# A change to a kernel

A Trainium2 kernel in raw Bass. Each change is traced through the code before it is run; then its result is given, and at the end why.

## The inputs

From the reference program:

~~~python
kernel_name = 'mk_seq_preln_d1_jaxref_r8_93ebb0'
_drawn_inputs = setup_inputs
def setup_inputs(seed: int=0):
    np.random.seed(seed)
    _w = jnp.asarray
    def _L0_attn_setup():
        import jax, jax.numpy as jnp
        import numpy as np
        from jax import lax
        N_EMBD = 128
        N_HEAD = 16
        HEAD_DIM = N_EMBD // N_HEAD
        EPS = 1e-06
        B, T = (4, 256)
        def _feature_map(x):
            return jax.nn.elu(x) + 1.0
        key = jax.random.key(seed)
        ks = jax.random.split(key, 5)
        scale = 1.0 / np.sqrt(N_EMBD)
        return {'x': jax.random.normal(ks[0], (B, T, N_EMBD), jnp.float32), 'W_attn': jax.random.normal(ks[1], (N_EMBD, 3 * N_EMBD), jnp.float32) * scale, 'b_attn': jax.random.normal(ks[2], (3 * N_EMBD,), jnp.float32) * 0.01, 'W_proj': jax.random.normal(ks[3], (N_EMBD, N_EMBD), jnp.float32) * scale, 'b_proj': jax.random.normal(ks[4], (N_EMBD,), jnp.float32) * 0.01}
    _L0_attn_in = _L0_attn_setup()
    def _L0_ffn_setup():
        import jax, jax.numpy as jnp
        import numpy as np
        B, S, D = (4, 256, 128)
        EXP = 4
        H = EXP * D
        E = 8
        TOP_K = 2
        key = jax.random.key(seed)
        ks = jax.random.split(key, 8)
        scale1 = 1.0 / np.sqrt(D)
        scale2 = 1.0 / np.sqrt(H)
        x = jax.random.normal(ks[0], (B, S, D), dtype=jnp.float32)
        W1 = jax.random.uniform(ks[1], (E, D, H), jnp.float32, -scale1, scale1)
        b1 = jax.random.uniform(ks[2], (E, H), jnp.float32, -scale1, scale1)
        W2 = jax.random.uniform(ks[3], (E, H, D), jnp.float32, -scale2, scale2)
        b2 = jax.random.uniform(ks[4], (E, D), jnp.float32, -scale2, scale2)
        Wr = jax.random.uniform(ks[5], (D, E), jnp.float32, -scale1, scale1)
        br = jax.random.uniform(ks[6], (E,), jnp.float32, -scale1, scale1)
        return {'input_emb': x, 'W1': W1, 'b1': b1, 'W2': W2, 'b2': b2, 'Wr': Wr, 'br': br}
    _L0_ffn_in = _L0_ffn_setup()
    _d = {'L0_attn_x': _L0_attn_in['x'], 'L0_attn_W_attn': _L0_attn_in['W_attn'], 'L0_attn_b_attn': _L0_attn_in['b_attn'], 'L0_attn_W_proj': _L0_attn_in['W_proj'], 'L0_attn_b_proj': _L0_attn_in['b_proj'], 'L0_ffn_W1': _L0_ffn_in['W1'], 'L0_ffn_b1': _L0_ffn_in['b1'], 'L0_ffn_W2': _L0_ffn_in['W2'], 'L0_ffn_b2': _L0_ffn_in['b2'], 'L0_ffn_Wr': _L0_ffn_in['Wr'], 'L0_ffn_br': _L0_ffn_in['br']}
    _x0 = _d['L0_attn_x']
    _d['L0_attn_x'] = jax.random.normal(jax.random.fold_in(jax.random.key(seed), 1), (16, 256, 128), dtype=_x0.dtype)
    del _x0
    return _d
def setup_inputs(seed=0):
    import zlib
    import numpy as np
    out = dict(_drawn_inputs(seed))
    spreads = {}
    factors = {'L0_attn_b_attn': 3.594, 'L0_attn_b_proj': 3.761, 'L0_ffn_b1': 3.826, 'L0_ffn_b2': 3.225}
    for name, (base, spread) in spreads.items():
        noise = np.random.default_rng([zlib.crc32(name.encode()), seed]).standard_normal(out[name].shape)
        drawn = base * np.exp(spread * noise) if base else spread * noise
        out[name] = jnp.asarray(drawn.astype(out[name].dtype))
    for name, factor in factors.items():
        out[name] = (out[name] * factor).astype(out[name].dtype)
    return out
~~~

## The kernel

This version passes the check below. Parts that the changes do not touch are left out, as marked.

~~~python
from contextlib import ExitStack
import concourse.bass as bass
from concourse import mybir
F32 = mybir.dt.float32
F16 = mybir.dt.float16
BF16 = mybir.dt.bfloat16
I32 = mybir.dt.int32
ALU = mybir.AluOpType
ACT = mybir.ActivationFunctionType
AX = mybir.AxisListType
def block_kernel(nc, x_d, wqkv_d, bqkv_d, wproj_d, bproj_d, w1_d, b1_d, w2_d, b2_d, wr_d, br_d, out_d):
    P = 128
    SEQS, T, D = x_d.shape
    NT = SEQS * T // P
    U = SEQS
    TPU = T // P
    H, DH = 16, D // 16
    E, _, HID = w1_d.shape
    HC = HID // P
    LN_EPS, DEN_EPS = 1e-5, 1e-6
    LOADS = 4
    TPL = NT // LOADS
    UPL = TPL // TPU
    assert TPU == 2 and D == P and U == 16
    NPL = DH + 1
    PLB = 3
    KVN = DH * D
    RING = 2
    X_SCALE = 2.0 ** 4
    W_TOP = 2.0 ** 9
    H_TOP = 2.0 ** 14
    B_ROWS = 96
    AHEAD = 4
    TOP = 2
    GPB = 2
    SLOTS = GPB * P
    NBLK = TOP * NT // GPB + E - 1
    REGION = NT * P
    ROW = D + 2
    YROWS = TOP * NT * P
    GROUPS = [3, 3, 3, 2, 2, 2, 1]
    NG = len(GROUPS)
    G_U0 = [sum(GROUPS[:g]) for g in range(NG)]
    G_LAST = [G_U0[g] + GROUPS[g] - 1 for g in range(NG)]
# ... lines 45 to 47 left out
    SCATTERS = 2 * NT
    W_CHUNK = 2
    XG = 4
    Y_LOADS = 8
    TPY = NT // Y_LOADS
    xv = x_d.rearrange("s (a p) d -> p (s a) d", p=P)
    ov = out_d.rearrange("s (a p) d -> p (s a) d", p=P)
    x_rows = nc.dram_tensor("x_rows", [E * REGION + SLOTS, ROW], F32).ap()
    y_rows = nc.dram_tensor("y_rows", [YROWS + NBLK * SLOTS + 1, D], F32).ap()
    b2_parts = nc.dram_tensor("b2_parts", [3, E, D], BF16).ap()
    yv = y_rows[0:YROWS, :].rearrange("(p t c) d -> p t c d", p=P, c=TOP)
    with ExitStack() as ctx:
        def sb(name, shape, dt=F32):
            return ctx.enter_context(nc.sbuf_tensor(name, shape, dt))
        def sem(name):
            return ctx.enter_context(nc.semaphore(name))
        ps = ctx.enter_context(nc.psum_tensor("ps", [P, 8, 512], F32))
# ... lines 65 to 79 left out
        bias_qk = sb("bias_qk", [B_ROWS, TPU, 2 * D], BF16)
        bias_v = sb("bias_v", [B_ROWS, TPU, D], BF16)
        bproj = sb("bproj", [P, D])
# ... lines 83 to 89 left out
        ident = sb("ident", [P, P])
        tri = sb("tri", [P, P])
        ones = sb("ones", [P, P])
# ... lines 93 to 124 left out
        picked = sb("picked", [P, NT + NG + 1, E], F16)
        prod = sb("prod", [P, TOP, max(GROUPS) * TPU, E])
        pos_f = sb("pos_f", [P, TOP, NT])
        pos_i = sb("pos_i", [P, TOP, NT], I32)
        sc = sb("sc", [P, 24])
        wm = sb("wm", [P, 2, E])
        cnt8 = sb("cnt8", [P, 2, E])
        cnt_i = sb("cnt_i", [P, E], I32)
        t8 = sb("t8", [P, 4, 2, E])
        t1 = sb("t1", [P, 16])
        diag = sb("diag", [P, 5, NBLK])
        table_i = sb("table_i", [P, 2, NBLK], I32)
        table_f = sb("table_f", [P, 3, NBLK])
# ... lines 138 to 145 left out
        def places(region):
            at = [0]
            def place(n, dt=F32):
                words = n if dt in (F32, I32) else n // 2
                at[0] += words
                assert at[0] <= region.shape[1]
                piece = region[:, at[0] - words:at[0]]
                return piece if dt == F32 else piece.bitcast(dt)
            return place
        in_xs = places(xs[0:B_ROWS].rearrange("p b t d -> p (b t d)"))
        bias_in, bias_rest = in_xs(3 * D), in_xs(3 * D)
        in_xsT = places(xsT[0:B_ROWS].rearrange("p b t -> p (b t)"))
        bias_high, bias_mid = in_xsT(3 * D, BF16), in_xsT(3 * D, BF16)
# ... lines 159 to 169 left out
        x_in = [sem(f"x_in{g}") for g in range(LOADS)]
# ... lines 171 to 173 left out
        small_in = [sem(f"small_in{g}") for g in range(7)]
        const_done = sem("const_done")
# ... lines 176 to 179 left out
        chain = sem("chain")
        bias_done = sem("bias_done")
        xb_done = sem("xb_done")
        bn_done = sem("bn_done")
        stats_done = sem("stats_done")
        rstd_done = sem("rstd_done")
        shift_done = sem("shift_done")
        norm_done = sem("norm_done")
        xT_done = sem("xT_done")
        xT_out = sem("xT_out")
        qkv_done = sem("qkv_done")
        exp_done = sem("exp_done")
        v_done = sem("v_done")
        phi_done = sem("phi_done")
        wmax_done = sem("wmax_done")
        wall_done = sem("wall_done")
        scale_done = sem("scale_done")
        wcast_done = sem("wcast_done")
        wlo_done = sem("wlo_done")
        b1T_done = sem("b1T_done")
        b1T_out = sem("b1T_out")
        b1s_done = sem("b1s_done")
# ... lines 202 to 208 left out
        y_done = sem("y_done")
# ... lines 210 to 249 left out
        mix_half = sem("mix_half")
        mix_done = sem("mix_done")
        out_done = sem("out_done")
        block = ctx.enter_context(nc.Block())
        def tiles(t, u):
            return t[:, u * TPU:(u + 1) * TPU]
        def tiles_of(g):
            return slice(G_U0[g] * TPU, (G_LAST[g] + 1) * TPU)
        def group_tiles(g):
            return GROUPS[g] * TPU
        def slots_of(g):
            first = G_U0[g] * TPU + g
            return slice(first, first + group_tiles(g) + 1)
        def turns_before(g):
            return sum(2 if n > 2 else 1 for n in GROUPS[:g])
        def scattered_by(n, c):
            return 16 * len(range(c, n, TOP))
        @block.sync
        def _(sp):
            for g in range(LOADS):
                sp.dma_start(x[:, g * TPL:(g + 1) * TPL, :], xv[:, g * TPL:(g + 1) * TPL, :]).then_inc(x_in[g], 16)
            sp.dma_start(wf[:, 0, :].rearrange("p (e h) -> p e h", e=E), w1_d.rearrange("e d h -> d e h")).then_inc(w1_in, 16)
            sp.dma_start(wf[:, 1, :].rearrange("p (e c d) -> p e c d", e=E, c=HC),
                         w2_d.rearrange("e (c p) d -> p e c d", p=P)).then_inc(w2_in, 16)
            sp.wait_ge(empty_done, 1)
            for e in range(E + 1):
                sp.dma_start(x_rows[e * REGION:e * REGION + SLOTS, :].rearrange("(p g) w -> p g w", g=GPB),
                             empty[:, :, :]).then_inc(empty_out, 16)
            sp.wait_ge(b2_done, 1)
            sp.dma_start(b2_parts.rearrange("r e d -> e r d"), b2hml[:, :, :]).then_inc(b2_in, 16)
            sp.wait_ge(b2_in, 16)
            sp.dma_start(b2p[:, :, :], b2_parts).then_inc(b2_in, 16)
            sp.wait_ge(table_done, 2)
            for c in range(TOP):
                sp.wait_ge(x_scattered[c], 16 * NT)
            regs = [sp.alloc_register(name=f"row{j}") for j in range(XG)]
            for n in range(NBLK):
                b = n % XG
                sp.load(regs[b:b + 1], table_i[0:1, 0, n:n + 1])
                row = sp.snap(regs[b], min_val=0, max_val=E * REGION)
                if n >= XG:
                    sp.wait_ge(turn_done, n - XG + 1)
                    sp.wait_ge(yid_done, n - XG + 1)
                sp.dma_start(xg_w[:, b, :], x_rows[bass.ds(row, SLOTS), :].rearrange("(p g) w -> p (g w)", g=GPB)
                             ).then_inc(loaded[b], 16)
            for b in range(XG):
                sp.wait_ge(y_scattered[b], 16 * GPB * len(range(b, NBLK, XG)))
            for g in range(Y_LOADS):
                gt = slice(g * TPY, (g + 1) * TPY)
                sp.dma_start(yg[:, gt], yv[:, gt]).then_inc(y_in[g], 16)
            for g in range(Y_LOADS):
                gt = slice(g * TPY, (g + 1) * TPY)
                sp.wait_ge(mix_done, g + 1)
                sp.dma_start(ov[:, gt, :], x[:, gt, :]).then_inc(out_done, 16)
            sp.wait_ge(out_done, 16 * Y_LOADS)
        @block.gpsimd
        def _(pool):
            nc.gpsimd.memset(ident[:], 0.0).then_inc(pchain, 1)
            nc.gpsimd.memset(ones[:], 1.0).then_inc(pchain, 1)
            nc.gpsimd.memset(neghalf[:], -0.5).then_inc(const_done, 1)
            nc.gpsimd.memset(neg1[:], -1.0).then_inc(const_done, 1)
            nc.gpsimd.memset(ones_b[:], 1.0).then_inc(const_done, 1)
            nc.gpsimd.memset(bias_qk[:], 0.0).then_inc(const_done, 1)
            nc.gpsimd.memset(bias_v[:], 0.0).then_inc(const_done, 1)
            pool.wait_ge(pchain, 2)
            nc.gpsimd.affine_select(out=ident[:], in_=ident[:], compare_op=ALU.not_equal, fill=1.0, base=0,
                                    pattern=[[-1, P]], channel_multiplier=1).then_inc(const_done, 1)
            nc.gpsimd.affine_select(out=tri[:], in_=ones[:], compare_op=ALU.is_ge, fill=0.0, base=0,
                                    pattern=[[1, P]], channel_multiplier=-1).then_inc(const_done, 1)
            def layer_norm_1(g):
                gt = slice(g * TPL, (g + 1) * TPL)
                pool.wait_ge(const_done, 7)
                pool.wait_ge(stats_done, g + 1)
                nc.gpsimd.tensor_tensor(rstd[:, 0, gt], lnt[:, 4, gt], neghalf[:, gt], ALU.pow).then_inc(rstd_done, 1)
                pool.wait_ge(rstd_done, g + 1)
                nc.gpsimd.tensor_tensor(shift[:, 0, gt], lnt[:, 3, gt], rstd[:, 0, gt], ALU.mult).then_inc(shift_done, 1)
            layer_norm_1(0)
            layer_norm_1(1)
            nc.gpsimd.memset(empty[:, :, :], 0.0).then_inc(empty_done, 1)
            nc.gpsimd.memset(ones3[:], 1.0).then_inc(late_done, 1)
            nc.gpsimd.memset(ones_h[:], 1.0).then_inc(late_done, 1)
            nc.gpsimd.memset(picked[:, 0, :], 0.0).then_inc(late_done, 1)
            nc.gpsimd.iota(ints[:, 0:E], [[1, E]], base=0, channel_multiplier=0).then_inc(late_done, 1)
            nc.gpsimd.iota(col_i[:], [[0, 1]], base=0, channel_multiplier=1).then_inc(late_done, 1)
            pool.wait_ge(late_done, 5)
            nc.gpsimd.tensor_copy(iota[:], ints[:, 0:E]).then_inc(late_done, 1)
            nc.gpsimd.tensor_copy(col[:], col_i[:]).then_inc(late_done, 1)
            nc.gpsimd.tensor_copy(ident_h[:], ident[:]).then_inc(late_done, 1)
            nc.gpsimd.affine_select(out=before_h[:], in_=ones_h[:], compare_op=ALU.is_ge, fill=0.0, base=-1,
                                    pattern=[[1, P]], channel_multiplier=-1).then_inc(late_done, 1)
            pool.wait_ge(late_done, 9)
            nc.gpsimd.tensor_scalar(iota8[:], iota[:], float(-E), None, ALU.add).then_inc(late_done, 1)
            nc.gpsimd.tensor_scalar(base_h[:, :, :], iota[0:1, :].unsqueeze(1).broadcast_to([1, max(GROUPS) * TPU, E]),
                                    float(REGION), None, ALU.mult).then_inc(late_done, 1)
            nc.gpsimd.iota(ints[:, :], [[TOP, NT]], base=0, channel_multiplier=TOP * NT).then_inc(late_done, 1)
            pool.wait_ge(late_done, 12)
            nc.gpsimd.tensor_copy(rows[:, :, D], ints[:, :]).then_inc(late_done, 1)
            nc.gpsimd.iota(slot_i[:, :, :], [[SLOTS, NBLK], [1, GPB]], base=0, channel_multiplier=GPB).then_inc(late_done, 1)
            pool.wait_ge(late_done, 14)
            nc.gpsimd.tensor_copy(slot_f[:, :], slot_i[:, 0, :]).then_inc(late_done, 1)
            nc.gpsimd.tensor_scalar(spare[:, :, :], slot_i[:, :, :], float(YROWS), None, ALU.add).then_inc(late_done, 1)
            def add_bproj(g):
                gt = slice(g * TPL, (g + 1) * TPL)
                pool.wait_ge(small_in[1], 16)
                pool.wait_ge(norm_done, (g + 1) * UPL)
                nc.gpsimd.tensor_tensor(x[:, gt], x[:, gt], bproj[:, :].unsqueeze(1).broadcast_to([P, TPL, D]),
                                        ALU.add).then_inc(xb_done, 1)
            layer_norm_1(2)
            add_bproj(0)
            layer_norm_1(3)
            for g in range(1, LOADS):
                add_bproj(g)
            def kv_products(u):
                pool.wait_ge(phi_done, u + 1)
                pool.wait_ge(v_done, u + 1)
                if u >= RING:
                    pool.wait_ge(pfx_done, (u - RING + 1) * TPU)
                for a in range(TPU):
                    t = u * TPU + a
                    k = qk[:, t, D:2 * D].rearrange("p (h i) -> p h i", i=DH)
                    vt = v[:, t, :].rearrange("p (h j) -> p j h", j=DH)
                    nc.gpsimd.tensor_tensor(kvt[:, u % RING, a].rearrange("p (j h i) -> p j h i", j=DH, i=DH),
                                            k.unsqueeze(1).broadcast_to([P, DH, H, DH]),
                                            vt.unsqueeze(3).broadcast_to([P, DH, H, DH]), ALU.mult).then_inc(kv_done, 1)
            def weights_low(n):
                e = n // 2
                pool.wait_ge(wcast_done, 2 * n + 2)
                if n % 2 == 0:
                    nc.gpsimd.tensor_tensor(w1l[:, e], wf[:, 0, e * HID:(e + 1) * HID], w1h[:, e], ALU.subtract).then_inc(wlo_done, 1)
                else:
                    ec = slice(e * HC, (e + 1) * HC)
                    nc.gpsimd.tensor_tensor(w2p[:, ec, 1], wf2[:, ec], w2p[:, ec, 0], ALU.subtract).then_inc(wlo_done, 1)
            def layer_norm_2(g):
                gt = tiles_of(g)
                pool.wait_ge(stats2_done, g + 1)
                nc.gpsimd.tensor_tensor(rstd[:, 1, gt], lnt[:, 4, gt], neghalf[:, gt], ALU.pow).then_inc(rstd2_done, 1)
                pool.wait_ge(rstd2_done, g + 1)
                nc.gpsimd.tensor_tensor(shift[:, 1, gt], lnt[:, 3, gt], rstd[:, 1, gt], ALU.mult).then_inc(shift2_done, 1)
            def scatter_x(n):
                t, c = n // TOP, n % TOP
                g = in_group[t // TPU]
                pool.wait_ge(pos_done, g + 1)
                pool.wait_ge(xl_done, t // TPU + 1)
                nc.gpsimd.indirect_dma_start(out=x_rows, out_offset=bass.IndirectOffsetOnAxis(ap=pos_i[:, c, t:t + 1], axis=0),
                                             in_=rows[:, t, :], in_offset=None).then_inc(x_scattered[c], 16)
            def scatters_at(s):
                ready = [n for n in range(SCATTERS) if G_LAST[in_group[n // TOP // TPU]] + 5 <= s]
                return len(ready)
            kv_products(0)
            kv_products(1)
            pool.wait_ge(wmax_done, 3)
            nc.gpsimd.partition_all_reduce(sc[:, 4:7], sc[:, 0:3], P, bass.bass_isa.ReduceOp.max).then_inc(wall_done, 1)
            pool.wait_ge(empty_out, 16 * (E + 1))
            sent, low = 0, 0
            for s in range(U):
                pool.wait_ge(step_done, s)
                if s + 2 < U:
                    kv_products(s + 2)
# ... lines 408 to 424 left out
            def scatter_y(n):
                pool.wait_ge(y_out, n + 1)
                pool.wait_ge(yid_done, n + 1)
                for g in range(GPB):
                    nc.gpsimd.indirect_dma_start(out=y_rows, in_=ysb[:, n % XG, g], in_offset=None,
                                                 out_offset=bass.IndirectOffsetOnAxis(ap=yid[:, n % XG, g:g + 1], axis=0)
                                                 ).then_inc(y_scattered[n % XG], 16)
# ... lines 432 to 434 left out
        def _(act):
            act.dma_start(bias_in[:, :], bqkv_d.partition_broadcast(B_ROWS)).then_inc(small_in[0], 16)
            act.dma_start(wqkv[:, :], wqkv_d).then_inc(wq_in, 16)
            act.dma_start(bproj[:, :], bproj_d.partition_broadcast(P)).then_inc(small_in[1], 16)
            act.dma_start(wproj[:, :], wproj_d).then_inc(small_in[2], 16)
            act.dma_start(wr[:, :], wr_d).then_inc(small_in[3], 16)
            act.dma_start(br[:, :], br_d.partition_broadcast(P)).then_inc(small_in[4], 16)
            act.dma_start(b1r[:, :], b1_d.rearrange("e (c p) -> (e c) p", p=P)).then_inc(small_in[5], 16)
            act.dma_start(b2r[:, :], b2_d).then_inc(small_in[6], 16)
            def norm(u):
                act.wait_ge(shift_done, u // UPL + 1)
                if u >= AHEAD:
                    act.wait_ge(xT_done, u - AHEAD + 1)
                for a in range(TPU):
                    t = u * TPU + a
                    ins = nc.scalar.activation(xn1[:, u % AHEAD, a], x[:, t], ACT.Identity, bias=shift[:, 0, t:t + 1],
                                               scale=rstd[:, 0, t:t + 1])
                ins.then_inc(norm_done, 1)
            def features(u):
                par = u % 2
                act.wait_ge(qkv_done, u + 1)
                if u >= 2:
                    act.wait_ge(phi_done, u - 1)
                nc.scalar.activation(e_s[:, par].rearrange("p t d -> p (t d)"), ps[:, 2 + par, :], ACT.Exp, bias=neg1[:, :]
                                     ).then_inc(exp_done, 1)
                nc.scalar.activation(tiles(v, u), ps[:, 4 + par, 0:T].rearrange("p (a d) -> p a d", a=TPU), ACT.Copy
                                     ).then_inc(v_done, 1)
# ... lines 462 to 471 left out
            def cast_weights(e):
                act.wait_ge(scale_done, 1)
                w1e = wf[:, 0, e * HID:(e + 1) * HID]
                ec = slice(e * HC, (e + 1) * HC)
                nc.scalar.activation(w1h[:, e], w1e, ACT.Copy, scale=sc[:, 12:13]).then_inc(wcast_done, 1)
                nc.scalar.activation(w1e, w1e, ACT.Copy, scale=sc[:, 12:13]).then_inc(wcast_done, 1)
                nc.scalar.activation(w2p[:, ec, 0], wf2[:, ec], ACT.Copy, scale=sc[:, 13:14]).then_inc(wcast_done, 1)
                nc.scalar.activation(wf2[:, ec], wf2[:, ec], ACT.Copy, scale=sc[:, 13:14]).then_inc(wcast_done, 1)
            def copy_yT(u):
                act.wait_ge(yT_done, u + 1)
                if u >= 2:
                    act.wait_ge(proj_done, u - 1)
                nc.scalar.activation(xT_s[:, u % 2, :], ps[:, 6, 0:T], ACT.Copy).then_inc(yT_out, 1)
            def copy_x2(u):
                act.wait_ge(proj_done, u + 1)
                nc.scalar.activation(tiles(x, u), ps[:, 7, 0:T].rearrange("p (a d) -> p a d", a=TPU), ACT.Copy).then_inc(x2_done, 1)
# ... lines 488 to 501 left out
            def copy_x2T(g):
                n = min(GROUPS[g], 2) * T
                act.wait_ge(x2T_done, turns_before(g) + 1)
                if g >= 1:
                    act.wait_ge(lg_done, g)
                nc.scalar.activation(xsT[:, 0:2, :].rearrange("p u t -> p (u t)")[:, 0:n], ps[:, 6, 0:n], ACT.Copy).then_inc(x2T_out, 1)
                if GROUPS[g] > 2:
                    act.wait_ge(x2T_done, turns_before(g) + 2)
                    nc.scalar.activation(xsT[:, 2, :], ps[:, 7, 0:T], ACT.Copy).then_inc(x2T_out, 1)
            def copy_logits(g):
                act.wait_ge(lg_done, g + 1)
                nc.scalar.activation(lg[:, tiles_of(g), :], ps[:, 7, 0:group_tiles(g) * E].rearrange("p (t e) -> p t e", e=E),
                                     ACT.Copy).then_inc(lg_out, 1)
# ... lines 515 to 534 left out
            def copy_turned(n):
                act.wait_ge(turn_done, n + 1)
                if n >= 2:
                    act.wait_ge(up_done, n - 1)
                nc.scalar.activation(xgT[:, n % 2].rearrange("p w n -> p (w n)"), ps[:, n % 2, :], ACT.Copy).then_inc(turn_out, 1)
            def hidden_high(n):
                act.wait_ge(pre_done, n + 1)
                if n >= 2:
                    act.wait_ge(down_done, n - 1)
                nc.scalar.activation(hh[:, n % 2], pre[:, n % 2], ACT.Relu).then_inc(hi_done, 1)
            def copy_y(n):
                act.wait_ge(down_done, n + 1)
                if n >= XG:
                    act.wait_ge(y_scattered[n % XG], 16 * GPB * ((n - XG) // XG + 1))
                nc.scalar.activation(ysb[:, n % XG], ps[:, 6 + n % 2, 0:GPB * D].rearrange("p (g d) -> p g d", g=GPB),
                                     ACT.Copy).then_inc(y_out, 1)
# ... lines 551 to 566 left out
        def _(dve):
            count = {"chain": 0}
            def link(ins):
                count["chain"] += 1
                ins.then_inc(chain, 1)
                dve.wait_ge(chain, count["chain"])
            def moments(t0, t1, sign):
                me, qe, mo, qo = (st[:, t0:t1, c] for c in (1, 2, 4, 5))
                l = [lnt[:, c, t0:t1] for c in range(7)]
                nc.vector.tensor_tensor(l[0], me, mo, ALU.add)
                link(nc.vector.tensor_tensor(l[1], me, mo, ALU.subtract))
                nc.vector.tensor_tensor(l[2], qe, qo, ALU.add)
                link(nc.vector.scalar_tensor_tensor(out=l[5], in0=l[1], scalar=0.25, in1=l[1], op0=ALU.mult, op1=ALU.mult))
                nc.vector.tensor_scalar(l[3], l[0], 0.5 * sign, None, ALU.mult)
                link(nc.vector.scalar_tensor_tensor(out=l[6], in0=l[2], scalar=1.0 / D, in1=l[5], op0=ALU.mult, op1=ALU.add))
            def variance(t0, t1, scale):
                return nc.vector.tensor_scalar(lnt[:, 4, t0:t1], lnt[:, 6, t0:t1], LN_EPS, scale, ALU.add, ALU.mult)
            dve.wait_ge(small_in[0], 16)
            link(nc.vector.tensor_scalar(bias_in[:, 0:2 * D], bias_in[:, 0:2 * D], 1.0, None, ALU.add))
            link(nc.vector.tensor_copy(bias_high[:, :], bias_in[:, :]))
            link(nc.vector.tensor_tensor(bias_rest[:, :], bias_in[:, :], bias_high[:, :], ALU.subtract))
            link(nc.vector.tensor_copy(bias_mid[:, :], bias_rest[:, :]))
            dve.wait_ge(const_done, 7)
            def bias_pieces(out, cols):
                n = cols.stop - cols.start
                twice = lambda a: a.unsqueeze(1).broadcast_to([1, TPU, n])
                nc.vector.tensor_copy(out[0:1], twice(bias_high[0:1, cols])).then_inc(bias_done, 1)
                nc.vector.tensor_copy(out[32:33], twice(bias_mid[32:33, cols])).then_inc(bias_done, 1)
                nc.vector.tensor_tensor(out[64:65], twice(bias_rest[64:65, cols]), twice(bias_mid[64:65, cols]),
                                        ALU.subtract).then_inc(bias_done, 1)
            bias_pieces(bias_qk, slice(0, 2 * D))
            bias_pieces(bias_v, slice(2 * D, 3 * D))
            def stats(t0, t1):
                for t in range(t0, t1):
                    nc.vector.bn_stats(st[:, t, :], x[:, t, :]).then_inc(bn_done, 1)
            def group_moments(g):
                dve.wait_ge(bn_done, (g + 1) * TPL)
                moments(g * TPL, (g + 1) * TPL, -1.0)
                variance(g * TPL, (g + 1) * TPL, 1.0).then_inc(stats_done, 1)
            def copy_xT(u):
                dve.wait_ge(xT_done, u + 1)
                if u >= 2:
                    dve.wait_ge(qkv_done, u - 1)
                nc.vector.tensor_copy(xT_s[:, u % 2, :], ps[:, u % 2, 0:T]).then_inc(xT_out, 1)
            def phi(u):
                par = u % 2
                dve.wait_ge(exp_done, u + 1)
                nc.vector.scalar_tensor_tensor(out=tiles(qk, u).rearrange("p a d -> p (a d)"),
                                               in0=e_s[:, par].rearrange("p t d -> p (t d)"), scalar=1.0,
                                               in1=ps[:, 2 + par, :], op0=ALU.min, op1=ALU.max).then_inc(phi_done, 1)
            def weights_max(e, w):
                nc.vector.tensor_reduce(wm[:, w, e:e + 1], wf[:, w, e * HID:(e + 1) * HID], AX.X, ALU.max,
                                        apply_absolute_value=True).then_inc(chain, 1)
                count["chain"] += 1
            for g in range(2):
                dve.wait_ge(x_in[g], 16)
                stats(g * TPL, (g + 1) * TPL)
                group_moments(g)
            copy_xT(0)
            copy_xT(1)
            for u in range(U):
                g = 2 + u // 4
                if g < LOADS and u % 4 < 2:
                    dve.wait_ge(x_in[g], 16)
                    stats(g * TPL + u % 4 * 4, g * TPL + u % 4 * 4 + 4)
                    if u % 4 == 1:
                        group_moments(g)
                if u + 2 < U:
                    copy_xT(u + 2)
                phi(u)
                if u >= 8:
                    w = (u - 8) // 4
                    dve.wait_ge((w1_in, w2_in)[w], 16)
                    for e in range((u - 8) % 4 * 2, (u - 8) % 4 * 2 + 2):
                        weights_max(e, w)
            dve.wait_ge(chain, count["chain"])
            for w in range(2):
                nc.vector.tensor_reduce(sc[:, w:w + 1], wm[:, w], AX.X, ALU.max).then_inc(wmax_done, 1)
            dve.wait_ge(b1T_out, 1)
            nc.vector.tensor_reduce(sc[:, 2:3], b1T[:, :], AX.X, ALU.max, apply_absolute_value=True).then_inc(wmax_done, 1)
            def scales():
                dve.wait_ge(wall_done, 1)
                i32 = lambda a, b: sc[:, a:b].bitcast(I32)
                EXPONENT = 0x7F800000
                link(nc.vector.tensor_scalar(sc[:, 8:10], sc[:, 4:6], 1e-18, None, ALU.max))
                link(nc.vector.tensor_scalar(i32(10, 12), i32(8, 10), EXPONENT, None, ALU.bitwise_and))
                link(nc.vector.scalar_tensor_tensor(out=sc[:, 14:15], in0=sc[:, 10:11], scalar=2.0 * D, in1=sc[:, 6:7],
                                                    op0=ALU.mult, op1=ALU.add))
                link(nc.vector.tensor_scalar(i32(15, 16), i32(14, 15), EXPONENT, None, ALU.bitwise_and))
                link(nc.vector.reciprocal(sc[:, 16:17], sc[:, 15:16]))
                link(nc.vector.reciprocal(sc[:, 9:10], sc[:, 11:12]))
                link(nc.vector.tensor_scalar(sc[:, 13:14], sc[:, 9:10], W_TOP, None, ALU.mult))
                link(nc.vector.tensor_scalar(sc[:, 17:18], sc[:, 16:17], H_TOP, None, ALU.mult))
                link(nc.vector.tensor_scalar(sc[:, 12:13], sc[:, 17:18], 1.0 / X_SCALE, None, ALU.mult))
                nc.vector.tensor_copy(sc[:, 18:19], sc[:, 12:13]).then_inc(scale_done, 1)
                link(nc.vector.tensor_tensor(sc[:, 19:20], sc[:, 17:18], sc[:, 13:14], ALU.mult))
                link(nc.vector.reciprocal(sc[:, 20:21], sc[:, 19:20]))
                dve.wait_ge(small_in[6], 16)
                link(nc.vector.tensor_scalar(b2s[:, :], b2r[:, :], sc[0:E, 19:20], None, ALU.mult))
                link(nc.vector.tensor_copy(b2hml[:, 0], b2s[:, :]))
                link(nc.vector.tensor_tensor(b2f[:, :], b2s[:, :], b2hml[:, 0], ALU.subtract))
                link(nc.vector.tensor_copy(b2hml[:, 1], b2f[:, :]))
                nc.vector.tensor_tensor(b2hml[:, 2], b2f[:, :], b2hml[:, 1], ALU.subtract).then_inc(b2_done, 1)
                dve.wait_ge(small_in[4], 16)
                link(nc.vector.tensor_scalar(br_s[:, :], br[:, :], X_SCALE, None, ALU.mult))
            def multiply(s, a):
                t = s * TPU + a
                dve.wait_ge(pfx_done, t + 1)
                if s >= 1:
                    dve.wait_ge(red_done, t - TPU + 1)
                q = qk[:, t, 0:D].unsqueeze(1).unsqueeze(1).broadcast_to([P, 3, PLB, D])
                nc.vector.tensor_tensor(m_s[:, a].rearrange("p (b j n) -> p b j n", b=3, j=PLB),
                                        ps[:, 3 * a:3 * a + 3, 0:PLB * D].rearrange("p b (j n) -> p b j n", j=PLB),
                                        q, ALU.mult).then_inc(m_done, 1)
            def reduce(s, a):
                dve.wait_ge(m_done, s * TPU + a + 1)
                nc.vector.tensor_reduce(nd[:, s % 2, a, :], m_s[:, a].rearrange("p (n i) -> p n i", i=DH), AX.X,
                                        ALU.add).then_inc(red_done, 1)
# ... lines 685 to 694 left out
            def statistics(u):
                dve.wait_ge(x2_done, u + 1)
                for a in range(TPU):
                    t = u * TPU + a
                    nc.vector.bn_stats(st[:, t, :], x[:, t, :]).then_inc(bn2_done, 1)
            def moments_2(g):
                gt = tiles_of(g)
                dve.wait_ge(bn2_done, gt.stop)
                moments(gt.start, gt.stop, -1.0)
                variance(gt.start, gt.stop, 1.0 / X_SCALE ** 2).then_inc(stats2_done, 1)
            def split_low(g):
                for u in range(G_U0[g], G_LAST[g] + 1):
                    dve.wait_ge(xh_done, u + 1)
                    nc.vector.tensor_tensor(tiles(rows_h, u)[:, :, D:2 * D], xs[:, u % 4], tiles(rows_h, u)[:, :, 0:D],
                                            ALU.subtract).then_inc(xl_done, 1)
            def choose(g):
# ... lines 711 to 715 left out
                def top(values, best, where, onehot):
                    link(nc.vector.tensor_reduce(best, values, AX.X, ALU.max))
                    link(nc.vector.tensor_tensor(scratch, values, over_e(best), ALU.is_equal))
                    link(nc.vector.tensor_tensor(r8[:, 2, 0:n, :], iota_t, scratch, ALU.mult))
                    link(nc.vector.tensor_reduce(where, r8[:, 2, 0:n, :], AX.X, ALU.min))
                    link(nc.vector.tensor_tensor(onehot, iota_t, over_e(where), ALU.is_equal))
# ... lines 722 to 729 left out
                with nc.allow_low_precision(reason="counts of at most 32 tiles, exact in fp16"):
                    nc.vector.tensor_reduce(picked[:, mine.stop, :], picked[:, mine, :].rearrange("p t e -> p e t"), AX.X,
                                            ALU.add).then_inc(picked_done, 1)
            def positions(g):
                gt = tiles_of(g)
                n = group_tiles(g)
                dve.wait_ge(rank_done, g + 1)
                rank = ps[:, 7, T:T + n * E].rearrange("p (t e) -> p t e", e=E)
                ins = nc.vector.tensor_tensor(prod[:, :, 0:n, :], hot[:, :, gt, :], rank.unsqueeze(1).broadcast_to([P, TOP, n, E]),
                                              ALU.mult)
                ins.then_inc(rank_out, 1)
                dve.wait_ge(rank_out, g + 1)
                link(nc.vector.tensor_reduce(pos_f[:, :, gt], prod[:, :, 0:n, :], AX.X, ALU.add))
                nc.vector.tensor_copy(pos_i[:, :, gt], pos_f[:, :, gt]).then_inc(pos_done, 1)
            dve.wait_ge(late_done, 16)
            for s in range(U):
                for a in range(TPU):
                    multiply(s, a)
                if s >= 1:
                    statistics(s - 1)
                reduce(s, 0)
                reduce(s, 1)
                quotient(s)
                if s == 0:
                    scales()
# ... lines 755 to 825 left out
            PER = 13
# ... lines 827 to 838 left out
            def hidden_low(n):
                dve.wait_ge(hi_done, n + 1)
                if n >= 2:
                    dve.wait_ge(down_done, n - 1)
                nc.vector.scalar_tensor_tensor(out=hl[:, n % 2], in0=pre[:, n % 2], scalar=0.0, in1=hh[:, n % 2],
                                               op0=ALU.max, op1=ALU.subtract).then_inc(lo_done, 1)
            def y_rows_of(n):
                dve.wait_ge(loaded[n % XG], 16 * (n // XG + 1))
                if n >= XG:
                    dve.wait_ge(y_scattered[n % XG], 16 * GPB * ((n - XG) // XG + 1))
                link(nc.vector.scalar_tensor_tensor(out=ytok[:, n % 2, :], in0=xg[:, n % XG, :, D + 1], scalar=table_f[:, 0, n:n + 1],
                                                    in1=xg[:, n % XG, :, D], op0=ALU.not_equal, op1=ALU.add))
                nc.vector.tensor_tensor(yid[:, n % XG, :], ytok[:, n % 2, :], aside[:, n, :], ALU.max).then_inc(yid_done, 1)
# ... lines 852 to 861 left out
            def mix(g):
                gt = slice(g * TPY, (g + 1) * TPY)
                dve.wait_ge(y_in[g], 16)
                for t in range(gt.start, gt.stop):
                    nc.vector.scalar_tensor_tensor(out=x[:, t], in0=yg[:, t, 1], scalar=r1[:, 7, t:t + 1], in1=x[:, t],
                                                   op0=ALU.mult, op1=ALU.add).then_inc(mix_half, 1)
                dve.wait_ge(mix_half, gt.stop)
                dve.wait_ge(first_done, gt.stop)
                nc.vector.tensor_tensor(x[:, gt], x[:, gt], yg[:, gt, 0], ALU.add).then_inc(mix_done, 1)
# ... lines 871 to 873 left out
        def _(pe):
            pe.wait_ge(const_done, 7)
            def turn_x(u):
                pe.wait_ge(norm_done, u + 1)
                if u >= 2:
                    pe.wait_ge(xT_out, u - 1)
                for a in range(TPU):
                    ins = nc.tensor.transpose(ps[:, u % 2, a * P:(a + 1) * P], xn1[:, u % AHEAD, a], ident[:, :])
                ins.then_inc(xT_done, 1)
# ... lines 883 to 910 left out
            def prefix(u, a):
                pe.wait_ge(kv_done, u * TPU + a + 1)
                if u >= 1:
                    pe.wait_ge(m_done, (u - 1) * TPU + a + 1)
                kv = [kvt[:, u % RING, b, :] for b in range(TPU)]
                k = [qk[:, u * TPU + b, D:2 * D] for b in range(TPU)]
                for g in range(3):
                    n = PLB * D if g < 2 else 2 * D
                    o = ps[:, 3 * a + g, 0:n]
                    cols = slice(g * PLB * D, g * PLB * D + n)
                    if a == 1:
                        nc.tensor.matmul(o, ones[:, :], kv[0][:, cols], start=True, stop=False)
                    nc.tensor.matmul(o, tri[:, :], kv[a][:, cols], start=(a == 0), stop=True)
                o = ps[:, 3 * a + 2, 2 * D:3 * D]
                if a == 1:
                    nc.tensor.matmul(o, ones[:, :], k[0], start=True, stop=False)
                nc.tensor.matmul(o, tri[:, :], k[a], start=(a == 0), stop=True).then_inc(pfx_done, 1)
            def turn_y(u):
                pe.wait_ge(y_done, u + 1)
                if u >= 1:
                    pe.wait_ge(yT_out, u)
                for a in range(TPU):
                    ins = nc.tensor.transpose(ps[:, 6, a * P:(a + 1) * P], y_s[:, u % 2, a], ident[:, :])
                ins.then_inc(yT_done, 1)
            def proj(u):
                if u >= 1:
                    pe.wait_ge(x2_done, u)
                o = ps[:, 7, 0:T]
                nc.tensor.matmul(o, ident[:, :], tiles(x, u).rearrange("p a d -> p (a d)"), start=True, stop=False)
                pe.wait_ge(yT_out, u + 1)
                for a in range(TPU):
                    ins = nc.tensor.matmul(ps[:, 7, a * P:(a + 1) * P], xT_s[:, u % 2, a * P:(a + 1) * P], wproj[:, :],
                                           start=False, stop=(a == TPU - 1))
                ins.then_inc(proj_done, 1)
            def turn_x2(g, bank, first, n, spaced):
                for i in range(n):
                    u = first + i
                    pe.wait_ge(xs_done, u + 1)
                    for a in range(TPU):
                        at = (i * TPU + a) * P
                        ins = nc.tensor.transpose(ps[:, bank, at:at + P], xs[:, u % 4, a], ident[:, :])
                ins.then_inc(x2T_done, 1)
            def ranked_by(s):
                return len([g for g in range(NG) if G_LAST[g] + 5 <= s]) if s < U else NG - 3 if s == U else NG - 2
            def turn_group(g):
                pe.wait_ge(yT_out, min(G_LAST[g] + 3, U))
                turn_x2(g, 6, G_U0[g], min(GROUPS[g], 2), 0)
                if GROUPS[g] > 2:
                    pe.wait_ge(x2_done, min(G_LAST[g] + 3, U))
                    if ranked_by(G_LAST[g] + 3):
                        pe.wait_ge(rank_out, ranked_by(G_LAST[g] + 3))
                    turn_x2(g, 7, G_U0[g] + 2, 1, 0)
# ... lines 963 to 987 left out
                ins.then_inc(rank_done, 1)
            pe.wait_ge(xT_out, U)
            pe.wait_ge(phi_done, U)
            pe.wait_ge(v_done, U)
            pe.wait_ge(b1T_out, 1)
            pe.wait_ge(small_in[2], 16)
            pe.wait_ge(xb_done, LOADS)
            prefix(0, 0)
            prefix(0, 1)
            for s in range(U):
                if s + 1 < U:
                    prefix(s + 1, 0)
                if s - 5 in ended_by:
                    ranks(ended_by[s - 5])
                if s - 3 in ended_by:
# ... lines 1003 to 1027 left out
            PER = 8
# ... lines 1029 to 1074 left out
            def load_experts(n):
                mine = regs[n // PER % 2][0:min(PER, NBLK - n)]
                pe.load(mine, table_i[0:1, 1, n:n + len(mine)])
                for j, reg in enumerate(mine):
                    experts[n + j] = reg
# ... lines 1080 to 1091 left out
_INS = ['L0_attn_x', 'L0_attn_W_attn', 'L0_attn_b_attn', 'L0_attn_W_proj', 'L0_attn_b_proj', 'L0_ffn_W1', 'L0_ffn_b1',
        'L0_ffn_W2', 'L0_ffn_b2', 'L0_ffn_Wr', 'L0_ffn_br']
def kernel(**inputs):
# ... lines 1095 to 1100 left out
    for name in _INS:
        a = _np.ascontiguousarray(inputs[name])
        arrays[f"in_{name}_dram"] = a
        args.append(nc.dram_tensor(f"in_{name}_dram", a.shape, _mybir.dt.from_np(a.dtype), kind="ExternalInput").ap())
    out = nc.dram_tensor("out_dram", inputs['L0_attn_x'].shape, F32, kind="ExternalOutput").ap()
# ... lines 1106 to 1109 left out
~~~

## The check

Each version is built for the chip and then run in the instruction-level simulator with its race detector on. The run must end, and the outputs must be finite and agree with the reference within bounds. A version can fail by a data race, a semaphore race, a deadlock, NaN or inf, wrong values, a read of memory that it has not written, or a refusal by the build. The simulator fills memory that was never written with NaN and refuses most reads of bytes that still belong to an earlier tile.

## Change 1, to the kernel above

~~~diff
--- before.py
+++ after.py
@@ -18,9 +18,9 @@
     E, _, HID = w1_d.shape
     HC = HID // P
     LN_EPS, DEN_EPS = 1e-5, 1e-6
-    LOADS = 4
-    TPL = NT // LOADS
-    UPL = TPL // TPU
+    LN_TILES = [0, 2, 8, 16, 24, 32]
+    LOADS = len(LN_TILES) - 1
+    TPB = 8
     assert TPU == 2 and D == P and U == 16
     NPL = DH + 1
     PLB = 3
@@ -128,6 +128,7 @@
         pos_i = sb("pos_i", [P, TOP, NT], I32)
         sc = sb("sc", [P, 24])
         wm = sb("wm", [P, 2, E])
+        max3 = sb("max3", [3, 4])
         cnt8 = sb("cnt8", [P, 2, E])
         cnt_i = sb("cnt_i", [P, E], I32)
         t8 = sb("t8", [P, 4, 2, E])
@@ -192,6 +193,8 @@
         v_done = sem("v_done")
         phi_done = sem("phi_done")
         wmax_done = sem("wmax_done")
+        maxT_done = sem("maxT_done")
+        max3_done = sem("max3_done")
         wall_done = sem("wall_done")
         scale_done = sem("scale_done")
         wcast_done = sem("wcast_done")
@@ -253,6 +256,7 @@
         block = ctx.enter_context(nc.Block())
         def tiles(t, u):
             return t[:, u * TPU:(u + 1) * TPU]
+        loaded_with = [g for g in range(LOADS) for _ in range(LN_TILES[g], LN_TILES[g + 1], TPU)]
         def tiles_of(g):
             return slice(G_U0[g] * TPU, (G_LAST[g] + 1) * TPU)
         def group_tiles(g):
@@ -267,7 +271,8 @@
         @block.sync
         def _(sp):
             for g in range(LOADS):
-                sp.dma_start(x[:, g * TPL:(g + 1) * TPL, :], xv[:, g * TPL:(g + 1) * TPL, :]).then_inc(x_in[g], 16)
+                gt = slice(LN_TILES[g], LN_TILES[g + 1])
+                sp.dma_start(x[:, gt, :], xv[:, gt, :]).then_inc(x_in[g], 16)
             sp.dma_start(wf[:, 0, :].rearrange("p (e h) -> p e h", e=E), w1_d.rearrange("e d h -> d e h")).then_inc(w1_in, 16)
             sp.dma_start(wf[:, 1, :].rearrange("p (e c d) -> p e c d", e=E, c=HC),
                          w2_d.rearrange("e (c p) d -> p e c d", p=P)).then_inc(w2_in, 16)
@@ -317,7 +322,7 @@
             nc.gpsimd.affine_select(out=tri[:], in_=ones[:], compare_op=ALU.is_ge, fill=0.0, base=0,
                                     pattern=[[1, P]], channel_multiplier=-1).then_inc(const_done, 1)
             def layer_norm_1(g):
-                gt = slice(g * TPL, (g + 1) * TPL)
+                gt = slice(LN_TILES[g], LN_TILES[g + 1])
                 pool.wait_ge(const_done, 7)
                 pool.wait_ge(stats_done, g + 1)
                 nc.gpsimd.tensor_tensor(rstd[:, 0, gt], lnt[:, 4, gt], neghalf[:, gt], ALU.pow).then_inc(rstd_done, 1)
@@ -325,6 +330,7 @@
                 nc.gpsimd.tensor_tensor(shift[:, 0, gt], lnt[:, 3, gt], rstd[:, 0, gt], ALU.mult).then_inc(shift_done, 1)
             layer_norm_1(0)
             layer_norm_1(1)
+            layer_norm_1(2)
             nc.gpsimd.memset(empty[:, :, :], 0.0).then_inc(empty_done, 1)
             nc.gpsimd.memset(ones3[:], 1.0).then_inc(late_done, 1)
             nc.gpsimd.memset(ones_h[:], 1.0).then_inc(late_done, 1)
@@ -349,16 +355,11 @@
             nc.gpsimd.tensor_copy(slot_f[:, :], slot_i[:, 0, :]).then_inc(late_done, 1)
             nc.gpsimd.tensor_scalar(spare[:, :, :], slot_i[:, :, :], float(YROWS), None, ALU.add).then_inc(late_done, 1)
             def add_bproj(g):
-                gt = slice(g * TPL, (g + 1) * TPL)
+                gt = slice(g * TPB, (g + 1) * TPB)
                 pool.wait_ge(small_in[1], 16)
-                pool.wait_ge(norm_done, (g + 1) * UPL)
-                nc.gpsimd.tensor_tensor(x[:, gt], x[:, gt], bproj[:, :].unsqueeze(1).broadcast_to([P, TPL, D]),
+                pool.wait_ge(norm_done, (g + 1) * TPB // TPU)
+                nc.gpsimd.tensor_tensor(x[:, gt], x[:, gt], bproj[:, :].unsqueeze(1).broadcast_to([P, TPB, D]),
                                         ALU.add).then_inc(xb_done, 1)
-            layer_norm_1(2)
-            add_bproj(0)
-            layer_norm_1(3)
-            for g in range(1, LOADS):
-                add_bproj(g)
             def kv_products(u):
                 pool.wait_ge(phi_done, u + 1)
                 pool.wait_ge(v_done, u + 1)
@@ -395,10 +396,14 @@
             def scatters_at(s):
                 ready = [n for n in range(SCATTERS) if G_LAST[in_group[n // TOP // TPU]] + 5 <= s]
                 return len(ready)
+            layer_norm_1(3)
+            add_bproj(0)
+            layer_norm_1(4)
             kv_products(0)
             kv_products(1)
-            pool.wait_ge(wmax_done, 3)
-            nc.gpsimd.partition_all_reduce(sc[:, 4:7], sc[:, 0:3], P, bass.bass_isa.ReduceOp.max).then_inc(wall_done, 1)
+            add_bproj(1)
+            add_bproj(2)
+            add_bproj(3)
             pool.wait_ge(empty_out, 16 * (E + 1))
             sent, low = 0, 0
             for s in range(U):
@@ -442,7 +447,7 @@
             act.dma_start(b1r[:, :], b1_d.rearrange("e (c p) -> (e c) p", p=P)).then_inc(small_in[5], 16)
             act.dma_start(b2r[:, :], b2_d).then_inc(small_in[6], 16)
             def norm(u):
-                act.wait_ge(shift_done, u // UPL + 1)
+                act.wait_ge(shift_done, loaded_with[u] + 1)
                 if u >= AHEAD:
                     act.wait_ge(xT_done, u - AHEAD + 1)
                 for a in range(TPU):
@@ -581,28 +586,13 @@
                 link(nc.vector.scalar_tensor_tensor(out=l[6], in0=l[2], scalar=1.0 / D, in1=l[5], op0=ALU.mult, op1=ALU.add))
             def variance(t0, t1, scale):
                 return nc.vector.tensor_scalar(lnt[:, 4, t0:t1], lnt[:, 6, t0:t1], LN_EPS, scale, ALU.add, ALU.mult)
-            dve.wait_ge(small_in[0], 16)
-            link(nc.vector.tensor_scalar(bias_in[:, 0:2 * D], bias_in[:, 0:2 * D], 1.0, None, ALU.add))
-            link(nc.vector.tensor_copy(bias_high[:, :], bias_in[:, :]))
-            link(nc.vector.tensor_tensor(bias_rest[:, :], bias_in[:, :], bias_high[:, :], ALU.subtract))
-            link(nc.vector.tensor_copy(bias_mid[:, :], bias_rest[:, :]))
-            dve.wait_ge(const_done, 7)
-            def bias_pieces(out, cols):
-                n = cols.stop - cols.start
-                twice = lambda a: a.unsqueeze(1).broadcast_to([1, TPU, n])
-                nc.vector.tensor_copy(out[0:1], twice(bias_high[0:1, cols])).then_inc(bias_done, 1)
-                nc.vector.tensor_copy(out[32:33], twice(bias_mid[32:33, cols])).then_inc(bias_done, 1)
-                nc.vector.tensor_tensor(out[64:65], twice(bias_rest[64:65, cols]), twice(bias_mid[64:65, cols]),
-                                        ALU.subtract).then_inc(bias_done, 1)
-            bias_pieces(bias_qk, slice(0, 2 * D))
-            bias_pieces(bias_v, slice(2 * D, 3 * D))
             def stats(t0, t1):
                 for t in range(t0, t1):
                     nc.vector.bn_stats(st[:, t, :], x[:, t, :]).then_inc(bn_done, 1)
             def group_moments(g):
-                dve.wait_ge(bn_done, (g + 1) * TPL)
-                moments(g * TPL, (g + 1) * TPL, -1.0)
-                variance(g * TPL, (g + 1) * TPL, 1.0).then_inc(stats_done, 1)
+                dve.wait_ge(bn_done, LN_TILES[g + 1])
+                moments(LN_TILES[g], LN_TILES[g + 1], -1.0)
+                variance(LN_TILES[g], LN_TILES[g + 1], 1.0).then_inc(stats_done, 1)
             def copy_xT(u):
                 dve.wait_ge(xT_done, u + 1)
                 if u >= 2:
@@ -620,15 +610,33 @@
                 count["chain"] += 1
             for g in range(2):
                 dve.wait_ge(x_in[g], 16)
-                stats(g * TPL, (g + 1) * TPL)
+                stats(LN_TILES[g], LN_TILES[g + 1])
                 group_moments(g)
+            dve.wait_ge(small_in[0], 16)
+            link(nc.vector.tensor_scalar(bias_in[:, 0:2 * D], bias_in[:, 0:2 * D], 1.0, None, ALU.add))
+            link(nc.vector.tensor_copy(bias_high[:, :], bias_in[:, :]))
+            link(nc.vector.tensor_tensor(bias_rest[:, :], bias_in[:, :], bias_high[:, :], ALU.subtract))
+            link(nc.vector.tensor_copy(bias_mid[:, :], bias_rest[:, :]))
+            dve.wait_ge(const_done, 7)
+            def bias_pieces(out, cols):
+                n = cols.stop - cols.start
+                twice = lambda a: a.unsqueeze(1).broadcast_to([1, TPU, n])
+                nc.vector.tensor_copy(out[0:1], twice(bias_high[0:1, cols])).then_inc(bias_done, 1)
+                nc.vector.tensor_copy(out[32:33], twice(bias_mid[32:33, cols])).then_inc(bias_done, 1)
+                nc.vector.tensor_tensor(out[64:65], twice(bias_rest[64:65, cols]), twice(bias_mid[64:65, cols]),
+                                        ALU.subtract).then_inc(bias_done, 1)
+            bias_pieces(bias_qk, slice(0, 2 * D))
+            bias_pieces(bias_v, slice(2 * D, 3 * D))
             copy_xT(0)
             copy_xT(1)
+            dve.wait_ge(x_in[2], 16)
+            stats(LN_TILES[2], LN_TILES[3])
+            group_moments(2)
             for u in range(U):
-                g = 2 + u // 4
+                g = 3 + u // 4
                 if g < LOADS and u % 4 < 2:
                     dve.wait_ge(x_in[g], 16)
-                    stats(g * TPL + u % 4 * 4, g * TPL + u % 4 * 4 + 4)
+                    stats(LN_TILES[g] + u % 4 * 4, LN_TILES[g] + u % 4 * 4 + 4)
                     if u % 4 == 1:
                         group_moments(g)
                 if u + 2 < U:
@@ -639,13 +647,17 @@
                     dve.wait_ge((w1_in, w2_in)[w], 16)
                     for e in range((u - 8) % 4 * 2, (u - 8) % 4 * 2 + 2):
                         weights_max(e, w)
-            dve.wait_ge(chain, count["chain"])
-            for w in range(2):
-                nc.vector.tensor_reduce(sc[:, w:w + 1], wm[:, w], AX.X, ALU.max).then_inc(wmax_done, 1)
             dve.wait_ge(b1T_out, 1)
             nc.vector.tensor_reduce(sc[:, 2:3], b1T[:, :], AX.X, ALU.max, apply_absolute_value=True).then_inc(wmax_done, 1)
+            dve.wait_ge(chain, count["chain"])
+            nc.vector.tensor_reduce(sc[:, 0:2], wm[:, :, :], AX.X, ALU.max).then_inc(wmax_done, 1)
+            def maxima_over_partitions():
+                dve.wait_ge(maxT_done, 1)
+                link(nc.vector.tensor_reduce(max3[:, 0:1], ps[0:3, 6, T:T + P], AX.X, ALU.max))
+                nc.vector.tensor_scalar(max3[:, 1:4], ident[0:3, 0:3], max3[:, 0:1], None, ALU.mult).then_inc(max3_done, 1)
             def scales():
                 dve.wait_ge(wall_done, 1)
+                link(nc.vector.tensor_copy(sc[:, 4:7], ps[:, 6, T + P:T + P + 3]))
                 i32 = lambda a, b: sc[:, a:b].bitcast(I32)
                 EXPONENT = 0x7F800000
                 link(nc.vector.tensor_scalar(sc[:, 8:10], sc[:, 4:6], 1e-18, None, ALU.max))
@@ -742,6 +754,7 @@
                 link(nc.vector.tensor_reduce(pos_f[:, :, gt], prod[:, :, 0:n, :], AX.X, ALU.add))
                 nc.vector.tensor_copy(pos_i[:, :, gt], pos_f[:, :, gt]).then_inc(pos_done, 1)
             dve.wait_ge(late_done, 16)
+            maxima_over_partitions()
             for s in range(U):
                 for a in range(TPU):
                     multiply(s, a)
@@ -935,6 +948,7 @@
             def proj(u):
                 if u >= 1:
                     pe.wait_ge(x2_done, u)
+                pe.wait_ge(xb_done, u * TPU // TPB + 1)
                 o = ps[:, 7, 0:T]
                 nc.tensor.matmul(o, ident[:, :], tiles(x, u).rearrange("p a d -> p (a d)"), start=True, stop=False)
                 pe.wait_ge(yT_out, u + 1)
@@ -991,8 +1005,11 @@
             pe.wait_ge(v_done, U)
             pe.wait_ge(b1T_out, 1)
             pe.wait_ge(small_in[2], 16)
-            pe.wait_ge(xb_done, LOADS)
+            pe.wait_ge(wmax_done, 2)
+            nc.tensor.transpose(ps[0:3, 6, T:T + P], sc[:, 0:3], ident[:, :]).then_inc(maxT_done, 1)
             prefix(0, 0)
+            pe.wait_ge(max3_done, 1)
+            nc.tensor.matmul(ps[:, 6, T + P:T + P + 3], ones[0:3, :], max3[:, 1:4], start=True, stop=True).then_inc(wall_done, 1)
             prefix(0, 1)
             for s in range(U):
                 if s + 1 < U:
~~~

### Trace

1. The hunks, in order.
- Constants: `LN_TILES = [0, 2, 8, 16, 24, 32]`, `LOADS` 4 to 5, `TPB = 8`; `TPL` and `UPL` go.
- New SBUF `max3` [3, 4]; new semaphores `maxT_done`, `max3_done`; a fifth `x_in`.
- `loaded_with` maps a unit to its load group.
- sync: x loads cut by `LN_TILES`.
- gpsimd: `layer_norm_1` ranges; call (2) moves ahead of `empty`; `add_bproj` in blocks of 8 tiles; calls (3), (4) interleave with `add_bproj(0)`, and `add_bproj(1)` to `(3)` follow `kv_products(1)`; `partition_all_reduce` goes.
- scalar: `norm` waits by `loaded_with`.
- vector: bias pieces move after two groups; group 2 follows `copy_xT(1)`; loop groups start at 3; `wmax_done` has two increments; new `maxima_over_partitions`; `scales` copies from bank 6.
- tensor: `proj` waits `xb_done` per block; a transpose and a matmul into bank 6 replace the pool reduction.

2. Tile ranges. `loaded_with` is u0→0, u1..3→1, u4..7→2, u8..11→3, u12..15→4. Sixteen entries. `norm(4)` waits `shift_done` 3, covering tiles 8 to 15. Vector loop: u=0 gives g=3 and tiles 16..19; u=1 gives 20..23 and `group_moments(3)` waiting `bn_done` 24; u=4,5 give g=4, tiles 24..31, `bn_done` 32; u=8 gives g=5, skipped. Groups 0, 1, 2 give `bn_done` 2, 8, 16. These match the slices.

3. Does the start-up deadlock? Pool `layer_norm_1(2)` waits `stats_done` 3, which follows `copy_xT(0)` and `copy_xT(1)`. Those need `norm(0)` and `norm(1)`, that is `shift_done` 1 and 2, which pool supplies earlier. The bias code waits `const_done` 7, all supplied by pool before any layer norm. `layer_norm_1(4)` waits `stats_done` 5 at vector u=5; up to there `copy_xT(6)` needs only group 2, and `copy_xT(7)` follows in u=5. `copy_xT(8)` at u=6 needs group 3, which pool finishes before call (4). The waits resolve. Whether hidden `qkv` uses the bias is left out, but `bias_done` has no dependence on later PE work.

4. Does `add_bproj` overwrite x too early? It waits `norm_done, (g + 1) * TPB // TPU` = 4, 8, 12, 16, so blocks end at tiles 8, 16, 24, 32. Statistics of those tiles precede their norm through `stats_done`, `shift_done`, `norm_done`. `proj(u)` waits `u * TPU // TPB + 1`: u=0..3→1, u=4→2, u=12→4, u=15→4, so tiles 6 and 7 fall in block 0 and tiles 8 and 9 in block 1. `copy_x2` writes x after `proj_done`, hence after the bias add.

5. Does moving `kv_products(0)` and `(1)` ahead of `add_bproj(1)` lose a wait? Each keeps `phi_done` and `v_done`; `kvt` slots 0 and 1 have no earlier reader printed. `add_bproj(3)` waits `norm_done` 16, produced by ACT without pool work beyond call (4). The declaration of `kvt` is left out.

6. The maxima. `wm[:, :, :]` is [P, 2, E], reduced on X to `sc[:, 0:2]`. `b1T` fills `sc[:, 2:3]`. Both increments precede `pe.wait_ge(wmax_done, 2)`, and `dve.wait_ge(chain, count["chain"])` covers all `weights_max`. The transpose takes [128, 3] to `ps[0:3, 6, T:T + P]`, [3, 128], fp32. Vector reduces it to `max3[:, 0:1]`, linked, then scales `ident[0:3, 0:3]` to a diagonal in `max3[:, 1:4]`. All operands start at partition 0. The matmul has K=3, M=128, N=3: ones transposed times the diagonal gives (m0, m1, m2) on every partition at columns 384..386. `ones` and `ident` are covered by `const_done` 7. Values and reads are sound, and T + P + 3 = 387 is within 512.

7. Can PE and vector wait on each other here? PE: transpose, `prefix(0, 0)` (needs `kv_done` 1, pool only), `max3_done`, matmul. Vector: `late_done` 16, `maxT_done`, `max3_done`, then `multiply(0, 0)` with `pfx_done` 1. No cycle. During `max3` vector reads bank 6 while `prefix(0, 0)` writes banks 0, 1, 2; the matmul into bank 6 waits for `max3_done`. No bank meeting.

8. Who else uses bank 6 between the matmul and its read? The read is `link(nc.vector.tensor_copy(sc[:, 4:7], ps[:, 6, T + P:T + P + 3]))` in `scales()`, called at s=0 after `quotient(s)`. It waits only `wall_done` 1. `turn_y(0)` writes `ps[:, 6, a * P:(a + 1) * P]` after `pe.wait_ge(y_done, u + 1)`, and `u >= 1` excludes the `yT_out` wait. `y_done` presumably comes from `quotient(0)`, whose body is left out, but the `scales` copy has no printed increment that `turn_y(0)` needs.

9. Could an intervening PE wait order it anyway? It would if `turn_y(0)` followed `prefix(2, 0)`, which needs `m_done` 3 and so `multiply(1, 0)`, issued after `scales`. Test: `turn_group` waits `yT_out, min(G_LAST[g] + 3, U)`, apparently called at s = G_LAST + 3 under `if s - 3 in ended_by`. Reaching `yT_out` = s there needs `turn_y(s - 1)` already issued, and the printed start of step s has only `prefix(s + 1, 0)` and `ranks` ahead. So `turn_y(0)` belongs to PE step 0, where `prefix(1, 0)` and `prefix(1, 1)` need only `m_done` 1 and 2, both before `quotient(0)`. No order arises.

10. Do disjoint columns excuse it? The Trainium skill's PSUM page states that two engines in one bank and quadrant collide even at different addresses. Vector reads columns 384..386 on all four quadrants while PE writes columns 0..255 of the same bank. Then `copy_yT(0)` on ACT reads bank 6 too, ordered behind `yT_done`. The passing kernel has a matching care: `turn_group` waits `rank_out` before bank 7 columns 0..255, although ranks sit at column T and up. Timing favours contact: if `quotient(0)` signals `y_done` at its end, the vector copy, with `wall_done` already met, starts as PE is released.

11. Remaining places. `scale_done` and later values follow the copy through `link`. Bits cleared by the matmul's start do not hurt, since bank 6 transposes do not accumulate. `max3` adds 16 bytes per partition.

12. Weighing. Ranges, counts and arithmetic hold. The one fault is the bank 6 read in `scales()` against `turn_y(0)`, with no printed wait between. It depends on hidden placement and on bank-level detection, but the printed waits point to it. The forecast is a PSUM bank conflict in step 0.

Verdict before the run: it fails with a data race (chance of passing: 36 in 100).

### Result

The version failed with a data race.

~~~text
PsumBankConflict: PSUM bank conflict (core 0): PE WRITE(ps) and the earlier DVE READ(ps) both use PSUM bank 6, partitions 0-31, and nothing orders them: the earlier instruction is DVE instruction #137 and engine PE is only synchronized with DVE instructions through #136.
Prior Instruction I-2384 : DVE TensorCopy wait:S[wall_done]>=1 out=[dt.float32@sc_set+4:[[24, 128], [1, 3]]] in=[dt.float32@ps_set+3456:[[4096, 128], [1, 3]]]  update:S[chain]++1
Current Instruction I-4203 :  PE Matmult wait:S[y_done]>=1 out=[dt.float32@ps_set+3072:[[4096, 128], [1, 128]]] in=[dt.float32@ident_set:[[128, 128], [1, 128]], dt.float32@y_s_set:[[512, 128], [1, 128]]] start_tensor_calc=True stop_tensor_calc=True is_transpose=True tile_size=(128, 128) tile_position=(0, 0) 
~~~

## Trying a fix

Step 8 found this fault. I-2384, DVE instruction #137, reads `ps_set+3456`, bank 6 column 384; I-4203, PE's transpose in `turn_y`, writes `ps_set+3072`, column 0, with DVE ordered only through #136. Moving the copy before `multiply(0, 0)` puts it ahead of the `y_done` increment.

~~~diff
--- before.py
+++ after.py
@@ -656,7 +656,7 @@
                 link(nc.vector.tensor_reduce(max3[:, 0:1], ps[0:3, 6, T:T + P], AX.X, ALU.max))
                 nc.vector.tensor_scalar(max3[:, 1:4], ident[0:3, 0:3], max3[:, 0:1], None, ALU.mult).then_inc(max3_done, 1)
-            def scales():
                 dve.wait_ge(wall_done, 1)
                 link(nc.vector.tensor_copy(sc[:, 4:7], ps[:, 6, T + P:T + P + 3]))
+            def scales():
                 i32 = lambda a, b: sc[:, a:b].bitcast(I32)
                 EXPONENT = 0x7F800000
~~~

The linked copy now completes before `multiply(0, 0)`, so the `y_done` that releases `turn_y(0)` comes after it. The earlier wait on `wall_done` adds no cycle: PE needs only `kv_done` from the pool and `max3_done`, already signalled, to reach that matmul. Chain counts follow the new issue order, and no space is added. What remains is a later fault in lines left out, or in the maxima's values, which the first failure hid; that risk is modest. Chance of passing: 85 in 100.

The patched version passed the check.

The run confirms that the moved copy ends the bank conflict and that the earlier `wall_done` wait neither deadlocks nor changes a value beyond the bounds; the patched version was not run on a chip. The patch cures the fault. It gives up only the chance to run `multiply(0, 0)` before the `wall_done` matmul finishes. That `y_done` is raised after the copy rests on left-out lines, which the message and the pass bear out.

## Why change 1 failed

The deciding rule is the one that the Trainium skill's PSUM page gives: two engines must be kept apart by bank × quadrant, not by address. Before the change these lines needed no such order, because `partition_all_reduce` left the maxima in SBUF and `scales()` read nothing from bank 6.

A chip can be harmed: the same page says that such an overlap raises `PSUM_COLLISION` and that colliding reads mostly return wrong data. Whether the timings meet on a chip was not run.

The trace in hindsight. The verdict before the run was right. Steps 8, 9 and 10 decide the case, and they hold. Step 8 took `y_done` from the left-out body of `quotient`, and step 9 placed `turn_y(0)` in left-out PE lines; the message bears out the missing order that both steps claimed. The doubt in step 12 about bank-level detection is settled too: the checker objects to disjoint columns of one bank. The patched version keeps the load groups, the `add_bproj` blocks and the maxima arithmetic that steps 2 to 7 examined.

To carry over. When a change adds a PSUM read in a bank and quadrant that another engine reuses afterwards, check that the reuse waits on something raised after that read completes. A signal raised by an earlier instruction of the reading engine does not cover it, even when the columns are disjoint.
